# A change to a kernel

A Trainium2 kernel in raw Bass. Each change is traced through the code before it is run; then its result is given, and at the end why.

## The kernel

This version passes the check below. Parts that the changes do not touch are left out, as marked.

~~~python
from contextlib import ExitStack
import concourse.bass as bass
from concourse import mybir
def perceiver_layer(nc, t, out):
    fp32 = mybir.dt.float32
    i32 = mybir.dt.int32
    u32 = mybir.dt.uint32
    ALU = mybir.AluOpType
    ACT = mybir.ActivationFunctionType
    AX = mybir.AxisListType
    x_in, ctx_in = t["x"], t["ctx_1024"]
    NL, NB, D = x_in.shape
    KEYS = ctx_in.shape[1]
    P = 128
    DH = D // P
    TOK = NL * NB
    PAIRS = TOK // P
    KT = KEYS // P
    TAIL = KEYS - KT * P
    KB = -(-KEYS // 512)
# ... lines 21 to 26 left out
    RING = 3
    QD = t["L0_attn_w_q"].shape[0]
    HEADS = 16
    HD = QD // HEADS
    DV = D // HEADS
    NP = NL // 2 + 1
# ... lines 33 to 38 stand in the diff
    TOPK = 2
    NK = NG * TOPK
    SLOTS = (TOPK * TOK + NE * (P - 1)) // P
    NOWHERE = TOPK * TOK
    ROW = D + 1
    cross = ExitStack()
    with cross:
        def sb(name, shape, dt=fp32):
            return cross.enter_context(nc.sbuf_tensor(name, shape, dt))
        def sem(name):
            return cross.enter_context(nc.semaphore(name))
        bank = [cross.enter_context(nc.psum_tensor(f"bank{n}", [P, 512], fp32)) for n in range(8)]
        mid = nc.dram_tensor("mid", [TOK, 2 * D], fp32).ap()
        rows_dram = nc.dram_tensor("rows_by_expert", [SLOTS * P, ROW], fp32).ap()
        y_dram = nc.dram_tensor("expert_out", [TOPK * TOK, D], fp32).ap()
        ident = sb("ident", [P, P])
        ones = sb("ones", [P, P])
        ring_mem = sb("ring", [P, RING * 2 * (KT + 1) * D])
# ... lines 57 to 65 stand in the diff
        qT_mem = sb("qT_all", [P, DH * TOK])
        qT_all = qT_mem[:, :].rearrange("p (d s) -> p d s", d=DH)
        q_now = sb("q_now", [P, DH, P])
        def views(mem, *shapes):
            at, got = 0, []
            for shape in shapes:
                size = 1
                for n in shape[1:]:
                    size *= n
                piece = mem[0:shape[0], at:at + size]
                if len(shape) > 2:
                    names = "abcd"[:len(shape) - 1]
                    piece = piece.rearrange(f"p ({' '.join(names)}) -> p {' '.join(names)}",
                                            **dict(zip(names[1:], shape[2:])))
                got.append(piece)
# ... lines 81 to 89 stand in the diff
        wqk = sb("wqk", [P, DH, D])
# ... lines 91 to 118 left out
        stats = sb("stats", [P, 2, 6])
        mv = sb("mv", [P, 2, 2])
        var = sb("var", [P, 2])
# ... lines 122 to 140 stand in the diff
        x1_all = qT_mem[:, :].rearrange("p (g c) -> p g c", c=D)
        x2_all = x_all
        router_T = sb("router_T", [P, DH, NE])
# ... lines 144 to 147 left out
        below = sb("below", [P, P])
# ... lines 149 to 163 stand in the diff
        gap_w = sb("gap_w", [P, NG])
        gap_e = sb("gap_e", [P, NG])
        gap_s = sb("gap_s", [P, NG])
# ... lines 167 to 171 left out
        cum_a = sb("cum_a", [P, 2 * NE])
        cum_b = sb("cum_b", [P, 2 * NE])
# ... lines 174 to 180 left out
        S = bank[0:KB]
# ... lines 182 to 221 left out
        pv_done = sem("pv_done")
# ... lines 223 to 236 left out
        prep_loaded = sem("prep_loaded")
        bconst_loaded = sem("bconst_loaded")
        masks_ready = sem("masks_ready")
# ... lines 240 to 258 stand in the diff
        k2_copied = sem("k2_copied")
        k_blk_ready = sem("k_blk_ready")
        s2_done = sem("s2_done")
        head_max_ready = sem("head_max_ready")
        shifted_ready = sem("shifted_ready")
# ... lines 264 to 270 stand in the diff
        o_copied = sem("o_copied")
        oT_done = sem("oT_done")
        oT_copied = sem("oT_copied")
        proj_done = sem("proj_done")
        x2_ready = sem("x2_ready")
        stat2_ready = sem("stat2_ready")
        mv2_ready = sem("mv2_ready")
        var2_ready = sem("var2_ready")
        rstd2_ready = sem("rstd2_ready")
        n2_ready = sem("n2_ready")
        n2b_ready = sem("n2b_ready")
        experts_loaded = sem("experts_loaded")
# ... lines 283 to 290 stand in the diff
        best_at_ready = sem("best_at_ready")
# ... lines 292 to 304 left out
        dest_ready = sem("dest_ready")
# ... lines 306 to 320 left out
        y_ready = sem("y_ready")
# ... lines 322 to 328 stand in the diff
        block = cross.enter_context(nc.Block())
        TGROUPS = [(kb, b, dh) for kb in range(KB - 1) for b in range(2) for dh in range(DH)] \
# ... lines 331 to 353 left out
        def _(sp):
# ... lines 355 to 363 left out
            def store(k):
                sp.wait_ge(n1_ready, k + 1)
                cols = mid.rearrange("(g q l) c -> l q g c", g=16, q=4)
                for b in range(2):
                    sp.dma_start(cols[bass.ds(2 * k + b, 1)].squeeze(0),
                                 stage[64 * b:64 * b + 64, :, :].rearrange("p a c -> p (a c)")).then_inc(stored, 16)
            sp.sem_inc(stored, 32)
# ... lines 371 to 377 stand in the diff
            sp.wait_ge(pv_done, 1)
            load(RING, 0)
            sp.wait_ge(blank_ready, 2)
            sp.dma_start(rows_dram.rearrange("(s p) c -> p s c", p=P),
                         blank[:, :].unsqueeze(1).broadcast_to([P, SLOTS, ROW])).then_inc(blanked, 16)
            with sp.Fori(0, (PAIRS - RING - 1) // RING) as it:
                for u in range(RING):
                    i = it * RING + (RING + 1 + u)
                    sp.wait_ge(pv_done, i - (RING - 1))
                    load(i, (RING + 1 + u) % RING)
                    store(i - RING - 1)
            for k in range(PAIRS - RING - 1, PAIRS):
# ... lines 390 to 406 stand in the diff
            load_rows(0, 0)
            load_rows(1, 1)
            with sp.Fori(0, (SLOTS - 3) // 2) as it:
# ... lines 410 to 431 left out
        def _(pool):
# ... lines 433 to 440 left out
            pool.iota(blank[:, D:ROW].bitcast(i32), pattern=[[0, 1]], base=NOWHERE, channel_multiplier=0)\
# ... lines 442 to 448 stand in the diff
            pool.affine_select(out=k_mask[:, :], in_=k_mask[:, :], compare_op=ALU.is_ge, fill=0.0, base=0,
                               pattern=[[-HD, HEADS]], channel_multiplier=1).then_inc(masks_ready, 1)
# ... lines 451 to 499 left out
            def keys_by_head(g):
                pool.wait_ge(k2_copied, g + 1)
                pool.tensor_tensor(k_blk, k_T.unsqueeze(2).broadcast_to([P, GB, HEADS, NP]),
                                   k_mask[:, :].unsqueeze(1).unsqueeze(3).broadcast_to([P, GB, HEADS, NP]),
                                   ALU.mult).then_inc(k_blk_ready, 1)
            def deviation2(k):
                pool.wait_ge(mv2_ready, k + 1)
                pool.tensor_tensor(var[:, 0:1], mv[:, 0, 1:2], eps[:, :], ALU.add).then_inc(var2_ready, 1)
                pool.wait_ge(var2_ready, k + 1)
# ... lines 509 to 536 stand in the diff
                    c = g * TOPK + k
                    pool.indirect_dma_start(rows_dram, bass.IndirectOffsetOnAxis(ap=place_i[:, c:c + 1], axis=0),
                                            n2[k][:, g, :], None).then_inc(scattered, 16)
# ... lines 540 to 546 left out
        def _(act):
# ... lines 548 to 554 left out
            for to, of in ((bv_b, "L0_xattn_bv"), (gamma_b, "L0_xattn_gamma"), (beta_b, "L0_xattn_beta")):
                act.dma_start(to[:, :], t[of].partition_broadcast(P)).then_inc(rest_loaded, 16)
            act.dma_start(w_q, t["L0_attn_w_q"]).then_inc(prep_loaded, 16)
# ... lines 558 to 568 stand in the diff
            act.copy(wqT[:, :, :].rearrange("p a b -> p (a b)"), bank[0][:, :]).then_inc(wT_copied, 1)
            act.wait_ge(wT_done, 2)
            act.copy(wkT[:, :, :].rearrange("p a b -> p (a b)"), bank[1][:, :]).then_inc(wT_copied, 1)
# ... lines 572 to 595 left out
            def turn(i, ahead=True, back1=True, back2=True):
                for use in range(0, len(USES), 2):
                    if ahead if USES[use][0] == "T" else back1:
                        copy_out(i, use)
                    if back1 and 1 <= use // 2 <= KB:
                        exps(i - 1, use // 2 - 1)
                    if back2 and use == 10:
                        UT_evac(i - 2)
            turn(0, back1=False, back2=False)
            turn(1, back2=False)
            with act.Fori(2, PAIRS) as i:
# ... lines 607 to 652 stand in the diff
                for hc in range(DH):
# ... lines 654 to 657 left out
            def rows_in(s, r):
                act.wait_ge(rowT_done, s + 1)
                act.copy(rowT[:, r].rearrange("p a b -> p (a b)"), bank[r][:, 0:D]).then_inc(rowT_copied, 1)
# ... lines 661 to 676 left out
        def _(pe):
# ... lines 678 to 698 left out
            for fc in range(DH):
# ... lines 700 to 706 stand in the diff
                        last = pe.transpose(bank[4 + n][:, fc * D + kd * P:fc * D + kd * P + P],
                                            of[:, kd, fc * P:fc * P + P], ident[:, :])
                last.then_inc(prep_done, 1)
            for k in range(DH):
# ... lines 711 to 719 stand in the diff
                (kind, n), to = USES[use], T[use % 2]
# ... lines 721 to 823 left out
            with pe.Fori(0, (PAIRS - RING) // RING) as it:
                for u in range(RING):
                    turn(it * RING + (RING + u), u, it + 1)
# ... lines 827 to 910 stand in the diff
                for a, w in enumerate((sh_gateT, sh_upT)):
                    for hc in range(DH):
                        if q >= 1:
# ... lines 914 to 920 stand in the diff
                for a in range(4):
# ... lines 922 to 951 left out
            def hidden_T(s, r):
                pe.wait_ge(hid_ready, s + 1)
                pe.transpose(bank[4 + r][:, 0:P], hid[:, r, :], ident[:, :]).then_inc(hidT_done, 1)
            def back(s, r):
                e = expert_of(s)
                pe.wait_ge(hidT_copied, s + 1)
# ... lines 958 to 964 stand in the diff
            gate_up(0, 0)
            with pe.Fori(0, (SLOTS - 1) // 2) as it:
# ... lines 967 to 976 left out
        def _(dve):
            dve.wait_ge(qk_loaded, 64)
            dve.tensor_copy(bk_rep[:, :, :], bk_col[:, :].unsqueeze(2).broadcast_to([P, DH, P])).then_inc(bk_rep_ready, 1)
            for n in range(4):
                dve.wait_ge(x_loaded[n], 16)
                for a in range(4 * n, 4 * n + 4):
                    dve.bn_stats(x_stats[:, a, :], x_all[:, a, :]).then_inc(x_stat_ready, 1)
# ... lines 984 to 994 stand in the diff
                mine = slice(NL * b, NL * b + NL)
                dve.tensor_copy(w_pick[mine, b, :], bank[0][mine, 300:300 + NP]).then_inc(wp_ready, 1)
                dve.tensor_copy(w_rep[mine, b, :, :], bank[0][mine, 300:300 + NP].unsqueeze(1).broadcast_to([NL, HG, NP]))\
# ... lines 998 to 1011 stand in the diff
                    dve.tensor_scalar(xn_all[:, a, :], x_all[:, a, :], x_mv[:, a, 0:1], x_rstd[:, a:a + 1],
                                      ALU.subtract, ALU.mult).then_inc(xn_ready, 1)
                for dh in range(DH):
# ... lines 1015 to 1069 left out
            def turn(i, ahead=True, back1=True, back2=True, back3=True):
                for use in range(1, len(USES), 2):
                    if ahead if USES[use][0] == "T" else back1:
                        copy_out(i, use)
                    if use == 3 and back3:
                        first_norm(i - 3)
                    if use == 5 and back2:
                        normalise(i - 2)
                    if use == 9:
                        if back1:
                            row_sum(i - 1)
                        if ahead:
                            block_max(i, 0)
                        if back3:
                            second_norm(i - 3)
                    if use == 13:
                        if ahead:
                            block_max(i, 1)
                        if back2:
                            residual(i - 2)
                if ahead:
                    block_max(i, 2)
                    block_max(i, 3)
                    row_max(i)
# ... lines 1094 to 1106 left out
            with dve.Fori(3, PAIRS) as i:
                turn(i)
# ... lines 1109 to 1169 stand in the diff
            dve.wait_ge(logits_ready, 1)
            for g in range(NG):
                dve.max(best[:, g, :], logits[:, g, :]).then_inc(best_ready, 1)
# ... lines 1173 to 1306 left out
~~~

## The check

Each version is built for the chip and then run in the instruction-level simulator with its race detector on. The run must end, and the outputs must be finite and agree with the reference within bounds. A version can fail by a data race, a semaphore race, a deadlock, NaN or inf, wrong values, a read of memory that it has not written, or a refusal by the build. The simulator fills memory that was never written with NaN and refuses most reads of bytes that still belong to an earlier tile.

## Change 1, to the kernel above

~~~diff
--- before.py
+++ after.py
@@ -33,6 +33,7 @@
     Q_SCALE = float(DV) ** -0.5
     NG = TOK // P
     GB = P // NL
+    KV_RING = 4
     HG = 6
     GROUPS = [(h, min(HG, HEADS - h)) for h in range(0, HEADS, HG)]
     NE, _, HID = t["L0_ffn_up_proj"].shape
@@ -57,9 +58,9 @@
         ring = ring_mem[:, :].rearrange("p (r b k c) -> p r b k c", r=RING, b=2, c=D)
         ctxT_mem = sb("ctxT", [P, 2 * DH * KEYS])
         ctxT = ctxT_mem[:, :].rearrange("p (b d k) -> p b d k", b=2, d=DH)
-        prob = sb("prob", [P, KEYS])
-        probT_mem = sb("probT", [P, (KT + 1) * P])
-        probT = probT_mem[:, :].rearrange("p (k q) -> p k q", q=P)
+        prob_mem = sb("prob", [P, KEYS + (KT + 1) * P])
+        prob = prob_mem[:, 0:KEYS]
+        probT = prob_mem[:, KEYS:].rearrange("p (k q) -> p k q", q=P)
         x_all = sb("x_all", [P, PAIRS, D])
         xn_mem = sb("xn_all", [P, PAIRS * ROW])
         xn_all = xn_mem[:, 0:PAIRS * D].rearrange("p (i c) -> p i c", c=D)
@@ -81,9 +82,9 @@
                 at += size
             return got
         third = ring_mem[:, 2 * 2 * (KT + 1) * D:]
-        wq, wk, w_q, w_out, sh_gate, sh_up, sh_down, router_w, w_kv4, bq_rep, xnT = views(
+        wq, wk, w_q, w_out, sh_gate, sh_up, sh_down, router_w, w_kv4, xnT = views(
             third, [P, DH, D], [P, DH, D], [P, D], [P, DH, D], [P, DH, D], [P, DH, D], [P, DH, D],
-            [NE, D], [NP, P], [NL, QD], [P, DH, 512])
+            [NE, D], [NP, P], [P, DH, 512])
         wv = sb("wv", [P, DH, D])
         wqT = sb("wqT", [P, DH, D])
         wkT = sb("wkT", [P, DH, D])
@@ -122,19 +123,16 @@
         rstd = sb("rstd", [P, 2])
         stage = sb("stage", [P, 2, D])
         w_qT = sb("w_qT", [P, DH, QD])
-        w_kT = sb("w_kT", [P, DH, QD])
         w_outT = sb("w_outT", [P, DH, D])
         bout_b = sb("bout_b", [P, D])
-        bq_scaled = sb("bq_scaled", [P, 1])
-        bq_perm = sb("bq_perm", [NL, QD])
+        bq2_col = sb("bq2_col", [P, 1])
         w_pick = sb("w_pick", [P, GB, NP])
         w_rep = sb("w_rep", [P, GB, HG, NP])
-        k_bias = sb("k_bias", [P, NP])
         k_mask = sb("k_mask", [P, HEADS])
         v_mask = sb("v_mask", [P, HEADS])
-        (kv_in, x_nT, vT, q_T, k_T, k_blk, v_blk, attn, attnT, o_sb, oT) = views(
-            ctxT_mem, [P, 3, D], [P, DH, P], [P, DH, GB * NP], [P, P], [P, GB, NP], [P, GB, HEADS, NP],
-            [P, GB, HEADS, DV], [P, HEADS, NP], [P, len(GROUPS), P], [P, D], [P, DH, P])
+        (kv_in, x_nT, q_T, q_nat, k_T, k_blk, v_blk_even, attn, attnT, o_sb, oT, n2_now) = views(
+            ctxT_mem, [P, KV_RING, D], [P, DH, P], [P, 2, P], [P, P], [P, GB, NP], [P, GB, HEADS, NP],
+            [P, GB, HEADS, DV], [P, HEADS, NP], [P, len(GROUPS), P], [P, D], [P, DH, P], [P, D])
         head_max = sb("head_max", [P, HEADS])
         head_sum = sb("head_sum", [P, HEADS])
         head_inv = sb("head_inv", [P, HEADS])
@@ -149,15 +147,18 @@
         lane = sb("lane", [P, NE])
         tile_no = sb("tile_no", [1, SLOTS + 1])
         blank = sb("blank", [P, ROW])
-        w_gu, w_down, n2_first, passed = views(ring_mem, [P, NE, DH, 2 * HID], [P, NE, D], [P, NG, ROW], [1, SLOTS + 1, NE])
+        w_gu, w_down, n2_first, n2T_low, passed = views(
+            ring_mem, [P, NE, DH, 2 * HID], [P, NE, D], [P, NG, ROW], [P, TOK], [1, SLOTS + 1, NE])
+        n2T_high, v_blk_odd = views(prob_mem, [P, TOK], [P, GB, HEADS, DV])
+        n2T = [n2T_low, n2T_high]
+        v_blk = [v_blk_even, v_blk_odd]
         n2_second = xn_mem[:, :].rearrange("p (g c) -> p g c", c=ROW)
         n2 = [n2_first, n2_second]
-        n2T_all = qT_all
         y_all = [qT_mem[:, :].rearrange("p (g c) -> p g c", c=D), xn_all]
-        logits, count_a = views(prob, [P, NG, NE], [P, 2 * NK, NE])
-        count_b, chosen = views(probT_mem, [P, 2 * NK, NE], [P, NK, NE])
-        (sh_silu, sh_hid, place, best, best_at, row_in, rowT, silu_g, hid, hidT, y_sb) = views(
-            ctxT_mem, [P, DH, 512], [P, 2, DH, 512], [P, NK, NE], [P, NG, 8], [P, NG, 8], [P, 2, ROW], [P, 2, DH, P],
+        logits, count_a, count_b, chosen, place = views(
+            qT_mem, [P, NG, NE], [P, 2 * NK, NE], [P, 2 * NK, NE], [P, NK, NE], [P, NK, NE])
+        (sh_silu, sh_hid, best, best_at, row_in, rowT, silu_g, hid, hidT, y_sb) = views(
+            ctxT_mem, [P, DH, 512], [P, 2, DH, 512], [P, NG, 8], [P, NG, 8], [P, 2, ROW], [P, 2, DH, P],
             [P, 2, HID], [P, 2, HID], [P, 2, P], [P, 2, D])
         best_at = best_at.bitcast(u32)
         best_f = sb("best_f", [P, NG, TOPK])
@@ -240,19 +241,16 @@
         prep_done = sem("prep_done")
         prep_copied = sem("prep_copied")
         small_copied = sem("small_copied")
-        kbias_done = sem("kbias_done")
-        kbias_copied = sem("kbias_copied")
-        perm_ready = sem("perm_ready")
         wp_ready = sem("wp_ready")
         zeroed = sem("zeroed")
-        mid_loaded = sem("mid_loaded")
         x1b_ready = sem("x1b_ready")
         xnT2_done = sem("xnT2_done")
         xnT2_copied = sem("xnT2_copied")
-        vT_done = sem("vT_done")
-        vT_copied = sem("vT_copied")
         vrep_done = sem("vrep_done")
         v_blk_ready = sem("v_blk_ready")
+        qN_done = sem("qN_done")
+        qN_copied = sem("qN_copied")
+        n2T_copied = sem("n2T_copied")
         q2_done = sem("q2_done")
         q2_copied = sem("q2_copied")
         k2_done = sem("k2_done")
@@ -264,7 +262,6 @@
         exp2_done = sem("exp2_done")
         head_sum_ready = sem("head_sum_ready")
         head_inv_ready = sem("head_inv_ready")
-        attn_ready = sem("attn_ready")
         attnT_done = sem("attnT_done")
         attnT_copied = sem("attnT_copied")
         pv2_done = sem("pv2_done")
@@ -283,8 +280,6 @@
         blank_ready = sem("blank_ready")
         blanked = sem("blanked")
         n2T_done = sem("n2T_done")
-        n2T_act = sem("n2T_act")
-        n2T_dve = sem("n2T_dve")
         logits_done = sem("logits_done")
         logits_ready = sem("logits_ready")
         best_ready = sem("best_ready")
@@ -322,7 +317,7 @@
         mixed_ready = sem("mixed_ready")
         out_ready = sem("out_ready")
         written = sem("written")
-        kv_loaded = [sem(f"kv_loaded{r}") for r in range(3)]
+        kv_loaded = [sem(f"kv_loaded{r}") for r in range(KV_RING)]
         row_loaded = [sem(f"row_loaded{r}") for r in range(2)]
         y_sent = [sem(f"y_sent{r}") for r in range(2)]
         y_loaded = [sem(f"y_loaded{n}") for n in range(4)]
@@ -371,7 +366,6 @@
             for i in range(RING):
                 if i == 2:
                     sp.wait_ge(prep_done, 5)
-                    sp.wait_ge(perm_ready, 1)
                     sp.wait_ge(wT_done, 2)
                     sp.wait_ge(qT_done, 8)
                 load(i, i)
@@ -390,17 +384,26 @@
                 store(k)
             sp.wait_ge(stored, 32 * (PAIRS + 1))
             def load_group(g, r):
-                sp.dma_start(kv_in[:, r, :], mid[bass.ds(g * P, P), D:2 * D]).then_inc(kv_loaded[r], 16)
-            for g in range(3):
+                rows = mid[bass.ds(g * P, P)]
+                sp.dma_start(kv_in[:, r, :], rows[:, D:2 * D]).then_inc(kv_loaded[r], 16)
+                sp.dma_start(x1_all[:, bass.ds(g, 1), :].squeeze(1), rows[:, 0:D]).then_inc(kv_loaded[r], 16)
+            def load_expert(e):
+                for a, of in enumerate(("gate", "up")):
+                    sp.dma_start(w_gu[:, bass.ds(e, 1), :, a * HID:(a + 1) * HID].squeeze(1),
+                                 t[f"L0_ffn_{of}_proj"][bass.ds(e, 1)].squeeze(0).rearrange("(k p) h -> p k h", p=P))\
+                        .then_inc(experts_loaded, 16)
+                sp.dma_start(w_down[:, bass.ds(e, 1), :].squeeze(1), t["L0_ffn_down_proj"][bass.ds(e, 1)].squeeze(0))\
+                    .then_inc(experts_loaded, 16)
+            for g in range(KV_RING):
                 load_group(g, g)
-            sp.dma_start(x1_all, mid.rearrange("(g p) c -> p g c", p=P)[:, :, 0:D]).then_inc(mid_loaded, 16)
-            with sp.Fori(0, NG // 3 - 1) as it:
-                for u in range(3):
-                    g = it * 3 + (3 + u)
-                    sp.wait_ge(vrep_done, g - 2)
+            for e in range(NE - (NG - KV_RING)):
+                load_expert(e)
+            with sp.Fori(1, NG // KV_RING) as it:
+                for u in range(KV_RING):
+                    g = it * KV_RING + u
+                    sp.wait_ge(vrep_done, g - (KV_RING - 1))
                     load_group(g, u)
-            sp.wait_ge(vrep_done, NG - 3)
-            load_group(NG - 1, (NG - 1) % 3)
+                    load_expert(g + (NE - NG))
             def load_rows(s, r):
                 sp.dma_start(row_in[:, r, :], rows_dram[bass.ds(s * P, P), :]).then_inc(row_loaded[r], 16)
             sp.wait_ge(scattered, 16 * NK)
@@ -442,7 +445,7 @@
                 .then_inc(blank_ready, 1)
             pool.memset(w_pick[:, :, :], 0.0).then_inc(zeroed, 1)
             pool.memset(w_rep[:, :, :, :], 0.0).then_inc(zeroed, 1)
-            pool.memset(k_mask[:, :], 1.0).then_inc(zeroed, 1)
+            pool.memset(k_mask[:, :], Q_SCALE).then_inc(zeroed, 1)
             pool.memset(v_mask[:, :], 1.0).then_inc(zeroed, 1)
             pool.memset(below[:, :], 1.0).then_inc(zeroed, 1)
             pool.wait_ge(zeroed, 5)
@@ -509,28 +512,39 @@
                 pool.tensor_tensor(rstd[:, 0:1], var[:, 0:1], m_half[:, 0:1], ALU.pow).then_inc(rstd2_ready, 1)
             def copy_rows(k):
                 pool.wait_ge(n2_ready, k + 1)
-                pool.tensor_copy(n2_second[:, bass.ds(k, 1), 0:D].squeeze(1),
-                                 n2_first[:, bass.ds(k, 1), 0:D].squeeze(1)).then_inc(n2b_ready, 1)
-            pool.wait_ge(mid_loaded, 16)
-            pool.tensor_tensor(x1_all, x1_all, bout_b[:, :].unsqueeze(1).broadcast_to([P, NG, D]), ALU.add)\
-                .then_inc(x1b_ready, 1)
+                for rows in n2:
+                    pool.tensor_copy(rows[:, bass.ds(k, 1), 0:D].squeeze(1), n2_now).then_inc(n2b_ready, 1)
+            def with_bias(g):
+                pool.wait_ge(xnT2_done, g + 1)
+                pool.tensor_tensor(x1_all[:, bass.ds(g, 1), :].squeeze(1), x1_all[:, bass.ds(g, 1), :].squeeze(1),
+                                   bout_b[:, :], ALU.add).then_inc(x1b_ready, 1)
+            def turn(i, ahead=True, back3=True, back4=True):
+                if ahead:
+                    with_bias(i)
+                if back4:
+                    copy_rows(i - 4)
+                if ahead:
+                    keys_by_head(i)
+                if back3:
+                    deviation2(i - 3)
             for k in range(TOPK):
                 pool.iota(n2[k][:, :, D].bitcast(i32), pattern=[[P, NG]], base=k * TOK, channel_multiplier=1)\
                     .then_inc(dest_ready, 1)
+            pool.memset(cum_a[:, 0:NE], 0.0).then_inc(dest_ready, 1)
+            pool.memset(cum_b[:, 0:NE], 0.0).then_inc(dest_ready, 1)
+            pool.wait_ge(bconst_loaded, 48)
+            for i in range(4):
+                turn(i, back3=i >= 3, back4=False)
+            with pool.Fori(4, NG) as i:
+                turn(i)
+            for i in range(NG, NG + 4):
+                turn(i, ahead=False, back3=i < NG + 3)
+            pool.wait_ge(x2_ready, NG)
             pool.memset(count_a[:, 0:NK, :], 0.0).then_inc(dest_ready, 1)
             pool.memset(count_b[:, 0:NK, :], 0.0).then_inc(dest_ready, 1)
-            pool.memset(cum_a[:, 0:NE], 0.0).then_inc(dest_ready, 1)
-            pool.memset(cum_b[:, 0:NE], 0.0).then_inc(dest_ready, 1)
-            keys_by_head(0)
-            with pool.Fori(0, NG - 1) as k:
-                keys_by_head(k + 1)
-                deviation2(k)
-                copy_rows(k)
-            deviation2(NG - 1)
-            copy_rows(NG - 1)
             pool.wait_ge(blanked, 16)
             pool.wait_ge(place_ready, 1)
-            pool.wait_ge(n2b_ready, NG)
+            pool.wait_ge(n2b_ready, TOPK * NG)
             pool.wait_ge(dest_ready, TOPK)
             for g in range(NG):
                 for k in range(TOPK):
@@ -558,11 +572,10 @@
             for q in range(GB):
                 act.dma_start(w_kv4[:, NL * q:NL * q + NL], t["L0_attn_w_kv"][0:NP, 0:NL]).then_inc(prep_loaded, 16)
             act.dma_start(router_w, t["L0_ffn_router_w"]).then_inc(prep_loaded, 16)
-            act.dma_start(bq_rep, t["L0_attn_b_q"].partition_broadcast(NL)).then_inc(prep_loaded, 16)
             for to, of in ((w_out, "L0_attn_w_out"), (sh_gate, "L0_ffn_sh_gate"), (sh_up, "L0_ffn_sh_up"),
                            (sh_down, "L0_ffn_sh_down")):
                 act.dma_start(to, t[of].rearrange("(k p) c -> p k c", p=P)).then_inc(prep_loaded, 16)
-            act.dma_start(bq_scaled[:, :], t["L0_attn_b_q"].rearrange("(p a) -> p a", a=1)).then_inc(bconst_loaded, 16)
+            act.dma_start(bq2_col[:, :], t["L0_attn_b_q"].rearrange("(p a) -> p a", a=1)).then_inc(bconst_loaded, 16)
             act.dma_start(bout_b[:, :], t["L0_attn_b_out"].partition_broadcast(P)).then_inc(bconst_loaded, 16)
             act.dma_start(rbias_b[:, :], t["L0_ffn_router_bias"].partition_broadcast(P)).then_inc(bconst_loaded, 16)
             act.wait_ge(wT_done, 1)
@@ -607,46 +620,39 @@
                 turn(i)
             turn(PAIRS, ahead=False)
             turn(PAIRS + 1, ahead=False, back1=False)
-            act.wait_ge(pv_done, PAIRS)
-            for k in range(DH):
-                for a, of in enumerate(("gate", "up")):
-                    act.dma_start(w_gu[:, :, k, a * HID:(a + 1) * HID],
-                                  t[f"L0_ffn_{of}_proj"][:, k * P:(k + 1) * P, :].rearrange("e p h -> p e h"))\
-                        .then_inc(experts_loaded, 16)
-            act.dma_start(w_down, t["L0_ffn_down_proj"].rearrange("e p c -> p e c")).then_inc(experts_loaded, 16)
-            def group_in(g):
-                act.wait_ge(xnT2_done, g + 1)
-                act.copy(x_nT.rearrange("p a b -> p (a b)"), bank[0][:, 0:D]).then_inc(xnT2_copied, 1)
-            def exp2(g):
-                act.wait_ge(shifted_ready, g + 1)
-                act.activation(attn, attn, ACT.Exp).then_inc(exp2_done, 1)
-            def v_and_q(g):
-                act.wait_ge(vT_done, g + 1)
-                act.copy(vT.rearrange("p a b -> p (a b)"), bank[1][:, 0:DH * GB * NP]).then_inc(vT_copied, 1)
-                act.wait_ge(q2_done, g + 1)
-                act.activation(q_T, bank[4][:, 0:P], ACT.Identity, bias=bq_scaled[:, 0:1], scale=Q_SCALE).then_inc(q2_copied, 1)
-            def weighted(g):
-                act.wait_ge(attnT_done, g + 1)
-                act.copy(attnT[0:HG * NP].rearrange("p a b -> p (a b)"), bank[6][0:HG * NP, 0:len(GROUPS) * P])\
-                    .then_inc(attnT_copied, 1)
-                act.wait_ge(pv2_done, g + 1)
-                act.copy(o_sb.rearrange("p (v h) -> p h v", h=HEADS),
-                         bank[7][:, 0:D].rearrange("p (h v) -> p h v", v=DV)).then_inc(o_copied, 1)
-                act.wait_ge(oT_done, g + 1)
-                act.copy(oT.rearrange("p a b -> p (a b)"), bank[0][:, D:2 * D]).then_inc(oT_copied, 1)
-            act.wait_ge(perm_ready, 2)
-            group_in(0)
-            v_and_q(0)
-            with act.Fori(1, NG) as g:
-                group_in(g)
-                exp2(g - 1)
-                v_and_q(g)
-                weighted(g - 1)
-            exp2(NG - 1)
-            weighted(NG - 1)
-            for n in range(0, 8, 2):
-                act.wait_ge(n2T_done, n + 1)
-                act.copy(n2T_all[:, 0, 512 * (n // 2):512 * (n // 2) + 512], bank[n][:, :]).then_inc(n2T_act, 1)
+            def turn(i, p, ahead=True, back1=True, back2=True, back3=True, back4=True):
+                if ahead:
+                    act.wait_ge(xnT2_done, i + 1)
+                    act.copy(x_nT.rearrange("p a b -> p (a b)"), bank[0][:, 0:D]).then_inc(xnT2_copied, 1)
+                if back2:
+                    act.wait_ge(attnT_done, i - 1)
+                    act.copy(attnT[0:HG * NP].rearrange("p a b -> p (a b)"), bank[6][0:HG * NP, 0:len(GROUPS) * P])\
+                        .then_inc(attnT_copied, 1)
+                if ahead:
+                    act.wait_ge(q2_done, i + 1)
+                    act.activation(q_T[:, p, :], bank[0][:, D:D + P], ACT.Identity, bias=bq2_col[:, 0:1]).then_inc(q2_copied, 1)
+                if back3:
+                    act.wait_ge(oT_done, i - 2)
+                    act.copy(oT.rearrange("p a b -> p (a b)"), bank[4][:, 0:D]).then_inc(oT_copied, 1)
+                if back1:
+                    act.wait_ge(shifted_ready, i)
+                    act.activation(attn, attn, ACT.Exp).then_inc(exp2_done, 1)
+                if ahead:
+                    act.wait_ge(qN_done, i + 1)
+                    act.copy(q_nat.rearrange("p (h d) -> p h d", h=HEADS),
+                             bank[1][:, 0:QD].rearrange("p (d h) -> p h d", h=HEADS)).then_inc(qN_copied, 1)
+                if back4:
+                    act.wait_ge(n2T_done, i - 3)
+                    for dh in range(DH):
+                        act.copy(n2T[dh][:, bass.ds((i - 4) * P, P)], bank[6][:, dh * P:dh * P + P]).then_inc(n2T_copied, 1)
+            act.wait_ge(bconst_loaded, 48)
+            for i in range(4):
+                turn(i, i % 2, True, i >= 1, i >= 2, i >= 3, False)
+            with act.Fori(2, NG // 2) as it:
+                for p in range(2):
+                    turn(it * 2 + p, p)
+            for i in range(NG, NG + 4):
+                turn(i, i % 2, False, i < NG + 1, i < NG + 2, i < NG + 3)
             act.wait_ge(gap_ready, 1)
             act.activation(gap_e[:, :], gap_w[:, :], ACT.Exp).then_inc(gap_exp, 1)
             for q in range(4):
@@ -700,7 +706,7 @@
                 last = pe.matmul(bank[3][:, D:D + 1], bk_rep[:, fc, :], bq_col[:, fc:fc + 1],
                                  start=fc == 0, stop=fc == DH - 1)
             last.then_inc(wqk_done, 1)
-            pe.wait_ge(prep_loaded, 16 * (GB + 7))
+            pe.wait_ge(prep_loaded, 16 * (GB + 6))
             for n, of in enumerate((w_out, sh_gate, sh_up, sh_down)):
                 for kd in range(DH):
                     for fc in range(DH):
@@ -711,9 +717,8 @@
                 pe.transpose(bank[0][:, k * QD:k * QD + QD], w_q[:, k * P:k * P + P], ident[:, :])
                 pe.transpose(bank[0][:, 256 + k * NE:256 + k * NE + NE], router_w[:, k * P:k * P + P], ident[0:NE, 0:NE])
             pe.transpose(bank[0][:, 300:300 + NP], w_kv4, ident[0:NP, 0:NP]).then_inc(prep_done, 1)
-            pe.wait_ge(perm_ready, 1)
+            pe.wait_ge(small_copied, 2)
             pe.wait_ge(wp_ready, 2 * GB)
-            pe.matmul(bank[1][:, 0:NP], bq_perm[:, :], w_pick[0:NL, 0, :], start=True, stop=True).then_inc(kbias_done, 1)
             pe.wait_ge(wqk_copied, 1)
             pe.wait_ge(prep_copied, 4)
             def fill(i, r, use):
@@ -827,84 +832,118 @@
             turn(PAIRS - 1, (PAIRS - 1) % RING, (PAIRS - 1) // RING)
             turn(PAIRS, PAIRS % RING, None, ahead=False)
             turn(PAIRS + 1, (PAIRS + 1) % RING, None, ahead=False, back1=False, before="last")
-            def group_keys(g, r, round_):
-                pe.wait_ge(kv_loaded[r], round_ * 16 + 16)
+            def rows_in(i, r, round_):
+                pe.wait_ge(kv_loaded[r], round_ * 32 + 32)
                 for dh in range(DH):
                     last = pe.transpose(bank[0][:, dh * P:dh * P + P], kv_in[:, r, dh * P:dh * P + P], ident[:, :])
                 last.then_inc(xnT2_done, 1)
-                for dh in range(DH):
-                    last = pe.matmul(bank[1][:, dh * GB * NP:(dh + 1) * GB * NP], kv_in[:, r, dh * P:dh * P + P],
-                                     w_pick[:, :, :].rearrange("p b n -> p (b n)"), start=True, stop=True)
-                last.then_inc(vT_done, 1)
-                pe.wait_ge(v_blk_ready, g * 2)
+            def values(i, r):
                 by_head = kv_in[:, r, :].rearrange("p (v h) -> p h v", h=HEADS)
                 for b in range(GB):
                     last = pe.matmul(bank[2 + b // 2][0:HG * NP, (b % 2) * D:(b % 2) * D + D],
                                      w_rep[:, b, :, :].rearrange("p h n -> p (h n)"), by_head, start=True, stop=True)
                 last.then_inc(vrep_done, 1)
-                pe.wait_ge(xnT2_copied, g + 1)
+            def queries(i):
+                pe.wait_ge(xnT2_copied, i + 1)
                 for k in range(DH):
-                    last = pe.matmul(bank[4][:, 0:P], w_qT[:, k, :], x_nT[:, k, :], start=k == 0, stop=k == DH - 1)
+                    last = pe.matmul(bank[0][:, D:D + P], w_qT[:, k, :], x_nT[:, k, :], start=k == 0, stop=k == DH - 1)
                 last.then_inc(q2_done, 1)
-                pe.wait_ge(vT_copied, g + 1)
-                for k in range(DH):
-                    last = pe.matmul(bank[1][:, 256:256 + GB * NP], w_kT[:, k, :], vT[:, k, :], start=k == 0, stop=k == DH - 1)
-                last.then_inc(k2_done, 1)
-            def group_scores(g):
-                pe.wait_ge(q2_copied, g + 1)
-                pe.wait_ge(k_blk_ready, g + 1)
+            def query_rows(i, p):
+                pe.wait_ge(q2_copied, i + 1)
+                pe.transpose(bank[1][:, 0:QD], q_T[:, p, :], ident[:, :]).then_inc(qN_done, 1)
+            def keys(i):
+                pe.wait_ge(qN_copied, i + 1)
+                pe.matmul(bank[1][:, QD:QD + GB * NP], q_nat,
+                          w_pick[:, :, :].rearrange("p b n -> p (b n)"), start=True, stop=True).then_inc(k2_done, 1)
+            def group_scores(k, p):
+                pe.wait_ge(k_blk_ready, k + 1)
                 for b in range(GB):
-                    last = pe.matmul(bank[5][NL * b:NL * b + NL, 0:HEADS * NP], q_T[:, NL * b:NL * b + NL],
+                    last = pe.matmul(bank[5][NL * b:NL * b + NL, 0:HEADS * NP], q_T[:, p, NL * b:NL * b + NL],
                                      k_blk[:, b].rearrange("p h n -> p (h n)"), start=True, stop=True)
                 last.then_inc(s2_done, 1)
-            def group_weigh(g):
-                pe.wait_ge(attn_ready, g + 1)
+            def attn_turned(k):
+                pe.wait_ge(exp2_done, k + 1)
                 flat = attn.rearrange("p h n -> p (h n)")
                 for j, (h, n) in enumerate(GROUPS):
                     last = pe.transpose(bank[6][0:n * NP, j * P:j * P + P], flat[:, h * NP:(h + n) * NP], ident[:, :])
                 last.then_inc(attnT_done, 1)
-                pe.wait_ge(attnT_copied, g + 1)
-                pe.wait_ge(v_blk_ready, g * 2 + 2)
-                pe.wait_ge(x2_ready, g + 1)
+            def weighted(k, p):
+                pe.wait_ge(attnT_copied, k + 1)
+                pe.wait_ge(v_blk_ready, k * 2 + 2)
                 for b in range(GB):
                     for j, (h, n) in enumerate(GROUPS):
                         last = pe.matmul(bank[7][NL * b:NL * b + NL, h * DV:(h + n) * DV], attnT[0:n * NP, j, NL * b:NL * b + NL],
-                                         v_blk[0:n * NP, b, h:h + n, :].rearrange("p h v -> p (h v)"), start=True, stop=True)
+                                         v_blk[p][0:n * NP, b, h:h + n, :].rearrange("p h v -> p (h v)"), start=True, stop=True)
                 last.then_inc(pv2_done, 1)
-            def group_out(g):
-                pe.wait_ge(o_copied, g + 1)
+            def out_turned(k):
+                pe.wait_ge(o_copied, k + 1)
                 for dh in range(DH):
-                    last = pe.transpose(bank[0][:, D + dh * P:D + dh * P + P], o_sb[:, dh * P:dh * P + P], ident[:, :])
+                    last = pe.transpose(bank[4][:, dh * P:dh * P + P], o_sb[:, dh * P:dh * P + P], ident[:, :])
                 last.then_inc(oT_done, 1)
-                pe.wait_ge(oT_copied, g + 1)
-                for k in range(DH):
-                    last = pe.matmul(bank[7][:, D:2 * D], oT[:, k, :], w_outT[:, k, :], start=k == 0, stop=k == DH - 1)
+            def out_product(k):
+                pe.wait_ge(oT_copied, k + 1)
+                for j in range(DH):
+                    last = pe.matmul(bank[4][:, D:2 * D], oT[:, j, :], w_outT[:, j, :], start=j == 0, stop=j == DH - 1)
                 last.then_inc(proj_done, 1)
+            def normed_turned(k):
+                pe.wait_ge(n2_ready, k + 1)
+                for dh in range(DH):
+                    last = pe.transpose(bank[6][:, dh * P:dh * P + P], n2_now[:, dh * P:dh * P + P], ident[:, :])
+                last.then_inc(n2T_done, 1)
+            def turn(i, r, round_, first=False, ahead=True, back1=True, back2=True, back3=True, back4=True, back5=True):
+                p = r % 2
+                if ahead:
+                    if not first:
+                        pe.wait_ge(q2_copied, i)
+                    rows_in(i, r, round_)
+                if back2:
+                    if back5:
+                        pe.wait_ge(n2T_copied, i * 2 - 8)
+                    attn_turned(i - 2)
+                if ahead:
+                    if not first:
+                        pe.wait_ge(v_blk_ready, i * 2)
+                    values(i, r)
+                    queries(i)
+                if back1:
+                    if back2:
+                        pe.wait_ge(shifted_ready, i - 1)
+                    group_scores(i - 1, 1 - p)
+                if back3:
+                    if back4:
+                        pe.wait_ge(x2_ready, i - 3)
+                    out_turned(i - 3)
+                if back2:
+                    if back3:
+                        pe.wait_ge(o_copied, i - 2)
+                    weighted(i - 2, p)
+                if ahead:
+                    if not first:
+                        pe.wait_ge(k2_copied, i)
+                    query_rows(i, p)
+                if back3:
+                    out_product(i - 3)
+                if back4:
+                    if back5:
+                        pe.wait_ge(n2T_copied, i * 2 - 8)
+                    normed_turned(i - 4)
+                if ahead:
+                    keys(i)
             pe.wait_ge(res_ready, PAIRS)
-            pe.wait_ge(kbias_copied, 1)
-            pe.wait_ge(small_copied, DH + 2)
-            group_keys(0, 0, 0)
-            group_scores(0)
-            with pe.Fori(0, (NG - 1) // 3) as it:
-                for u in range(3):
-                    g = it * 3 + (u + 1)
-                    group_keys(g, (u + 1) % 3, it + (u + 1) // 3)
-                    group_weigh(g - 1)
-                    group_scores(g)
-                    group_out(g - 1)
-            group_weigh(NG - 1)
-            group_out(NG - 1)
-            for n in range(8):
-                q, dh = n // 2, n % 2
-                pe.wait_ge(n2_ready, 4 * q + 4)
-                for a in range(4):
-                    last = pe.transpose(bank[n][:, a * P:a * P + P], n2_first[:, 4 * q + a, dh * P:dh * P + P], ident[:, :])
-                last.then_inc(n2T_done, 1)
-            pe.wait_ge(n2T_act, 4)
-            pe.wait_ge(n2T_dve, 4)
+            for i in range(KV_RING):
+                turn(i, i, 0, i == 0, True, i >= 1, i >= 2, i >= 3, False, False)
+            turn(KV_RING, 0, 1, back5=False)
+            for i in range(KV_RING + 1, 2 * KV_RING):
+                turn(i, i % KV_RING, 1)
+            with pe.Fori(2, NG // KV_RING) as it:
+                for r in range(KV_RING):
+                    turn(it * KV_RING + r, r, it)
+            for i in range(NG, NG + 4):
+                turn(i, i % KV_RING, None, False, False, i < NG + 1, i < NG + 2, i < NG + 3)
+            pe.wait_ge(n2T_copied, DH * NG)
             for g in range(NG):
                 for k in range(DH):
-                    last = pe.matmul(bank[0][:, g * NE:g * NE + NE], n2T_all[:, k, g * P:g * P + P], router_T[:, k, :],
+                    last = pe.matmul(bank[0][:, g * NE:g * NE + NE], n2T[k][:, g * P:g * P + P], router_T[:, k, :],
                                      start=k == 0, stop=k == DH - 1)
             last.then_inc(logits_done, 1)
             def shared_up(q):
@@ -914,7 +953,7 @@
                             pe.wait_ge(shared_hid_ready if a else shared_silu, DH * (q - 1) + hc + 1)
                         for k in range(DH):
                             last = pe.matmul(bank[1 + DH * a + hc][:, :], w[:, k, hc * P:hc * P + P],
-                                             n2T_all[:, k, 512 * q:512 * q + 512], start=k == 0, stop=k == DH - 1)
+                                             n2T[k][:, 512 * q:512 * q + 512], start=k == 0, stop=k == DH - 1)
                         last.then_inc(shared_up_done, 1)
             def shared_down(q):
                 pe.wait_ge(shared_hid_ready, DH * q + DH)
@@ -958,7 +997,7 @@
                 pe.matmul(bank[6 + r][:, 0:D], hidT[:, r, :], w_down[:, bass.ds(e, 1), :].squeeze(1), start=True, stop=True)\
                     .then_inc(down_done, 1)
             pe.wait_ge(expert_step, 4)
-            pe.wait_ge(experts_loaded, 16 * (2 * DH + 1))
+            pe.wait_ge(experts_loaded, 16 * 3 * NE)
             pe.wait_ge(shared_added, NG)
             pe.wait_ge(place_ready, 1)
             rows_T(0, 0, 0)
@@ -984,11 +1023,6 @@
                 for a in range(4 * n, 4 * n + 4):
                     dve.wait_ge(x_stat_ready, a + 1)
                     dve.bn_aggr(x_mv[:, a, :], x_stats[:, a, :]).then_inc(x_mv_ready, 1)
-            dve.wait_ge(prep_loaded, 16 * (GB + 7))
-            dve.tensor_copy(bq_perm[:, :].rearrange("p (h d) -> p h d", h=HEADS),
-                            bq_rep.rearrange("p (d h) -> p h d", h=HEADS)).then_inc(perm_ready, 1)
-            dve.wait_ge(bconst_loaded, 48)
-            dve.tensor_scalar(bq_scaled[:, :], bq_scaled[:, :], Q_SCALE, None, ALU.mult).then_inc(perm_ready, 1)
             dve.wait_ge(prep_done, 5)
             dve.wait_ge(zeroed, 5)
             for b in range(GB):
@@ -998,14 +1032,8 @@
                     .then_inc(wp_ready, 1)
             dve.tensor_copy(w_qT[:, :, :].rearrange("p a b -> p (a b)"), bank[0][:, 0:DH * QD])\
                 .then_inc(small_copied, 1)
-            for k in range(DH):
-                dve.tensor_copy(w_kT[:, k, :].rearrange("p (h d) -> p h d", h=HEADS),
-                                bank[0][:, k * QD:k * QD + QD].rearrange("p (d h) -> p h d", h=HEADS))\
-                    .then_inc(small_copied, 1)
             dve.tensor_copy(router_T[:, :, :].rearrange("p a b -> p (a b)"), bank[0][:, 256:256 + DH * NE])\
                 .then_inc(small_copied, 1)
-            dve.wait_ge(kbias_done, 1)
-            dve.tensor_copy(k_bias[:, :], bank[1][:, 0:NP]).then_inc(kbias_copied, 1)
             dve.wait_ge(x_rstd_ready, 1)
             for n in range(4):
                 for a in range(4 * n, 4 * n + 4):
@@ -1109,61 +1137,87 @@
             turn(PAIRS, ahead=False)
             turn(PAIRS + 1, ahead=False, back1=False)
             turn(PAIRS + 2, ahead=False, back1=False, back2=False)
-            def keys_out(g):
-                dve.wait_ge(k2_done, g + 1)
-                dve.tensor_tensor(k_T, bank[1][:, 256:256 + GB * NP].rearrange("p (b n) -> p b n", b=GB),
-                                  k_bias[:, :].unsqueeze(1).broadcast_to([P, GB, NP]), ALU.add).then_inc(k2_copied, 1)
-            def values_by_head(g):
+            scores_ = bank[5][:, 0:HEADS * NP].rearrange("p (h n) -> p h n", h=HEADS)
+            wide = [P, HEADS, NP]
+            def shifted(k):
+                dve.wait_ge(s2_done, k + 1)
+                dve.tensor_reduce(head_max[:, :], scores_, AX.X, ALU.max).then_inc(head_max_ready, 1)
+                dve.wait_ge(head_max_ready, k + 1)
+                dve.tensor_tensor(attn, scores_, head_max[:, :].unsqueeze(2).broadcast_to(wide), ALU.subtract)\
+                    .then_inc(shifted_ready, 1)
+            def normed(k, first=False):
+                dve.wait_ge(rstd2_ready, k + 1)
+                if not first:
+                    dve.wait_ge(n2T_done, k)
+                    dve.wait_ge(n2b_ready, k * TOPK)
+                dve.tensor_scalar(n2_now, x2_all[:, bass.ds(k, 1), :].squeeze(1),
+                                  mv[:, 0, 0:1], rstd[:, 0:1], ALU.subtract, ALU.mult).then_inc(n2_ready, 1)
+            def head_sums(k):
+                dve.wait_ge(exp2_done, k + 1)
+                dve.tensor_reduce(head_sum[:, :], attn, AX.X, ALU.add).then_inc(head_sum_ready, 1)
+            def head_inverse(k):
+                dve.wait_ge(head_sum_ready, k + 1)
+                dve.wait_ge(o_copied, k)
+                dve.reciprocal(head_inv[:, :], head_sum[:, :]).then_inc(head_inv_ready, 1)
+            def divided(k):
+                dve.wait_ge(pv2_done, k + 1)
+                dve.wait_ge(head_inv_ready, k + 1)
+                dve.tensor_tensor(o_sb.rearrange("p (v h) -> p h v", h=HEADS), bank[7][:, 0:D].rearrange("p (h v) -> p h v", v=DV),
+                                  head_inv[:, :].unsqueeze(2).broadcast_to([P, HEADS, DV]), ALU.mult).then_inc(o_copied, 1)
+            def values_by_head(i, p):
                 rows = HG * NP
-                dve.wait_ge(vrep_done, g + 1)
+                dve.wait_ge(vrep_done, i + 1)
                 for a in range(2):
-                    dve.tensor_tensor(v_blk[0:rows, 2 * a:2 * a + 2],
+                    dve.tensor_tensor(v_blk[p][0:rows, 2 * a:2 * a + 2],
                                       bank[2 + a][0:rows, :].rearrange("p (b h v) -> p b h v", b=2, h=HEADS),
                                       v_mask[0:rows, :].unsqueeze(1).unsqueeze(3).broadcast_to([rows, 2, HEADS, DV]),
                                       ALU.mult).then_inc(v_blk_ready, 1)
-            def softmax(g):
-                scores_ = bank[5][:, 0:HEADS * NP].rearrange("p (h n) -> p h n", h=HEADS)
-                wide = [P, HEADS, NP]
-                dve.wait_ge(s2_done, g + 1)
-                dve.tensor_reduce(head_max[:, :], scores_, AX.X, ALU.max).then_inc(head_max_ready, 1)
-                dve.wait_ge(head_max_ready, g + 1)
-                dve.tensor_tensor(attn, scores_, head_max[:, :].unsqueeze(2).broadcast_to(wide), ALU.subtract)\
-                    .then_inc(shifted_ready, 1)
-                dve.wait_ge(exp2_done, g + 1)
-                dve.tensor_reduce(head_sum[:, :], attn, AX.X, ALU.add).then_inc(head_sum_ready, 1)
-                dve.wait_ge(head_sum_ready, g + 1)
-                dve.reciprocal(head_inv[:, :], head_sum[:, :]).then_inc(head_inv_ready, 1)
-                dve.wait_ge(head_inv_ready, g + 1)
-                dve.tensor_tensor(attn, attn, head_inv[:, :].unsqueeze(2).broadcast_to(wide), ALU.mult).then_inc(attn_ready, 1)
-            def group_norm(g):
-                dve.wait_ge(proj_done, g + 1)
-                dve.tensor_tensor(x2_all[:, bass.ds(g, 1), :].squeeze(1), bank[7][:, D:2 * D],
-                                  x1_all[:, bass.ds(g, 1), :].squeeze(1), ALU.add).then_inc(x2_ready, 1)
-                dve.wait_ge(x2_ready, g + 2)
+            def keys_out(i):
+                dve.wait_ge(k2_done, i + 1)
+                dve.tensor_copy(k_T, bank[1][:, QD:QD + GB * NP].rearrange("p (b n) -> p b n", b=GB)).then_inc(k2_copied, 1)
+            def summed(k):
+                dve.wait_ge(proj_done, k + 1)
+                dve.wait_ge(x1b_ready, k + 1)
+                dve.tensor_tensor(x2_all[:, bass.ds(k, 1), :].squeeze(1), bank[4][:, D:2 * D],
+                                  x1_all[:, bass.ds(k, 1), :].squeeze(1), ALU.add).then_inc(x2_ready, 1)
+                dve.wait_ge(x2_ready, k + 1)
                 dve.tensor_copy(seen[:, :], mv[:, 0, 0:1])
-                dve.bn_stats(stats[:, 0, :], x2_all[:, bass.ds(g, 1), :].squeeze(1)).then_inc(stat2_ready, 1)
-                dve.wait_ge(stat2_ready, g + 1)
+                dve.bn_stats(stats[:, 0, :], x2_all[:, bass.ds(k, 1), :].squeeze(1)).then_inc(stat2_ready, 1)
+                dve.wait_ge(stat2_ready, k + 1)
                 dve.tensor_copy(seen[:, :], stats[:, 0, 0:1])
                 dve.bn_aggr(mv[:, 0, :], stats[:, 0, :]).then_inc(mv2_ready, 1)
-                dve.wait_ge(rstd2_ready, g + 1)
-                dve.tensor_scalar(n2_first[:, bass.ds(g, 1), 0:D].squeeze(1), x2_all[:, bass.ds(g, 1), :].squeeze(1),
-                                  mv[:, 0, 0:1], rstd[:, 0:1], ALU.subtract, ALU.mult).then_inc(n2_ready, 1)
-            dve.wait_ge(x1b_ready, 1)
+            def turn(i, p, ahead=True, back1=True, back2=True, back3=True, back4=True):
+                if back1:
+                    shifted(i - 1)
+                if back4:
+                    normed(i - 4, first=back4 == "first")
+                if back1:
+                    head_sums(i - 1)
+                if back2:
+                    divided(i - 2)
+                if back1:
+                    if back2:
+                        head_inverse(i - 1)
+                    else:
+                        dve.wait_ge(head_sum_ready, i)
+                        dve.reciprocal(head_inv[:, :], head_sum[:, :]).then_inc(head_inv_ready, 1)
+                if ahead:
+                    values_by_head(i, p)
+                    if back1:
+                        dve.wait_ge(k_blk_ready, i)
+                    keys_out(i)
+                if back3:
+                    summed(i - 3)
             dve.wait_ge(masks_ready, 11)
-            dve.sem_inc(x2_ready, 1)
-            keys_out(0)
-            values_by_head(0)
-            with dve.Fori(0, NG - 1) as k:
-                softmax(k)
-                keys_out(k + 1)
-                dve.wait_ge(pv2_done, k + 1)
-                values_by_head(k + 1)
-                group_norm(k)
-            softmax(NG - 1)
-            group_norm(NG - 1)
-            for n in range(1, 8, 2):
-                dve.wait_ge(n2T_done, n + 1)
-                dve.tensor_copy(n2T_all[:, 1, 512 * (n // 2):512 * (n // 2) + 512], bank[n][:, :]).then_inc(n2T_dve, 1)
+            for i in range(4):
+                turn(i, i % 2, True, i >= 1, i >= 2, i >= 3, False)
+            turn(4, 0, back4="first")
+            turn(5, 1)
+            with dve.Fori(3, NG // 2) as it:
+                for p in range(2):
+                    turn(it * 2 + p, p)
+            for i in range(NG, NG + 4):
+                turn(i, i % 2, False, i < NG + 1, i < NG + 2, i < NG + 3)
             dve.wait_ge(logits_done, 1)
             dve.tensor_tensor(logits, bank[0][:, 0:NG * NE].rearrange("p (g e) -> p g e", g=NG),
                               rbias_b[:, :].unsqueeze(1).broadcast_to([P, NG, NE]), ALU.add).then_inc(logits_ready, 1)
~~~

### Trace

1. Hunks in diff order.
- `KV_RING = 4`. `prob` and `probT` become parts of `prob_mem`. `bq_rep` leaves the third ring slot.
- `w_kT`, `bq_perm` and `k_bias` go; `bq2_col` comes. The `ctxT_mem`, `ring_mem`, `prob_mem` and `qT_mem` views are redrawn: `q_T` doubled, `q_nat`, `n2_now`, `n2T_low`/`n2T_high`, `v_blk` even/odd; `logits`, counts, `chosen`, `place` move into `qT_mem`.
- Semaphores: `perm_ready`, `kbias_*`, `mid_loaded`, `vT_*`, `attn_ready`, `n2T_act`, `n2T_dve` go; `qN_*` and `n2T_copied` come.
- SP: group loads bring `kv_in` and `x1_all`, 32 per round; experts load one at a time.
- Pool: `k_mask` holds `Q_SCALE`; bias, copies, keys and deviation form a pipeline.
- ACT, PE and DVE: the group stage becomes a software pipeline up to four groups deep over banks 0 to 7; logits and shared products read `n2T[k]`; prep counts shrink.

2. Sizes. `g=16, q=4` in `store` gives NG=16, NL=32, GB=4, TOK=2048; D=256, DH=2, QD=128, NP=17, DV=16. Four `block_max` calls give KB=4, so KEYS is at least 1537 and KT+1 at least 13. `load_expert(g + (NE - NG))` starts at g=4. Is the expert index ever negative? NE is not printed. Prep columns `256 + 2*NE` up to 300 allow NE up to 22, and NE=16 makes the ranges 0..3 and 4..15, all 16 experts. The wait `16 * 3 * NE` equals three DMAs each. NE=16 is the reading taken.

3. Do the views fit, in fp32 elements?
- `ctxT_mem`: 1024+256+256+128+68+1088+1024+272+384+256+256+256 = 5268, against at least 6148.
- `prob_mem`: 2048+1024 = 3072, against at least 3201.
- `ring_mem` with HID=128: 8192+4096+4112+2048+768 = 19216, against 19968.
- `qT_mem`: 256+1024+1024+512+512 = 3328, against 4096.
All fit, and total allocation shrinks.

4. Prep counts. `prep_loaded` receives w_q 1, w_kv4 4, router 1, and four more: 10 = GB+6. `bconst_loaded` receives 3 DMAs, 48. `small_copied` receives two increments, and PE waits 2. `w_pick` and `w_rep` are covered by `wp_ready, 2 * GB`. Who orders `rbias_b` for DVE, whose wait went? Pool waits `bconst_loaded, 48` before its first `x1b_ready`, and DVE waits `x1b_ready, k + 1`: ordered.

5. Is the key arithmetic kept? Old k was permuted w_q rows times picked inputs, plus `bq` times the summed picks. New `q_T` holds the biased, unscaled query. Its transpose is copied from `(d h)` to `(h d)` and contracted over tokens with `w_pick`, so the bias enters through the same sum. `Q_SCALE` moved from the query to `k_mask`, whose off-head entries `affine_select` fills with 0. Softmax division moved after the value product; `head_inv` per head is broadcast over DV. Same values.

6. SP. `load_group(g)` waits `vrep_done, g - 3`, so `values(g-4)`, the last reader of the slot, is over. At g=4: slot 0, `vrep_done` 1, PE then waits 1*32+32 = 64. At g=15: slot 3, `vrep_done` 12, PE waits 3*32+32 = 128. Two DMAs share the semaphore; could one make the wait pass early? Only the full 32 meets it, and the next round is issued after PE passed the previous wait. Ring bytes for experts are free after `stored, 32 * (PAIRS + 1)`, because SP waited for every `n1_ready`.

7. Pool's iota into `n2[k][:, :, D]` no longer waits for `mid_loaded`. Can it hit live ring bytes? The preceding cross-stage Pool loop is left out. The final norm needs a deviation by the same structure as `deviation2`, which would follow `residual(15)`, after `pv_done`. The printed lines do not show this wait, so it stays the least visible point; nothing printed makes it fail.

8. PE turn i against the bank readers.
- Bank 0: `rows_in(i)` waits `q2_copied, i`; `queries(i)` waits `xnT2_copied, i+1`, so ACT has left the bank.
- Bank 1: `query_rows(i)` waits `k2_copied, i`; `keys(i)` waits `qN_copied, i+1`.
- Banks 2 and 3: `v_blk_ready, i*2`.
- Bank 4: `out_turned(i-3)` waits `x2_ready, i-3`, that is `summed(i-4)`; `out_product` waits `oT_copied`.
- Bank 5: `shifted_ready, i-1`.
- Bank 7: `o_copied, i-2`.
Every bank has ACT and DVE out before PE writes.

9. Bank 6 has two uses. `attn_turned(i-2)` waits `n2T_copied, 2i-8`, exactly the two copies of group i-5. `normed_turned(i-4)` follows `weighted(i-2)`, which waited `attnT_copied, i-1`. At i=4 there is nothing older, so `back5=False` is right; at i=5 the wait is 2; at i=19 it is 30. Closed.

The Trainium skill's PSUM page says a `first_mm` matmul clears bits over the whole bank. Can that break a sum? `queries` and `out_product` each issue their two accumulating matmuls consecutively, so nothing intervenes.

10. SBUF reuse.
- `v_blk[p]` is rewritten by `values_by_head(i)` while `weighted(i-2)` uses the same parity. DVE calls `divided(i-2)` first, waiting `pv2_done, i-1`: ordered.
- `q_T[p]`: ACT waits `q2_done, i+1`; PE issued `group_scores(i-2)` in turn i-1. The skill's TensorE page says matmuls complete in program order.
- `attn`: `shifted(i-1)` waits `s2_done, i`, after `attn_turned(i-2)`.
- `k_blk`: Pool waits `k2_copied, i+1`, whose `k2_done` follows `group_scores(i-1)`. `k_T`: DVE waits `k_blk_ready, i`.
- `o_sb`: `pv2_done, i-1` follows `out_turned(i-3)` on PE.
- `n2_now`: `normed(k)` waits `n2T_done, k` and `n2b_ready, 2k`.
- `mv` and `rstd`: `normed(i-4)` runs before `summed(i-3)`, and Pool rewrites `rstd` only after that `mv2_ready`.

11. Same-engine reuse on DVE. `head_sums(i-1)` overwrites what `reciprocal(i-2)` read. Is a wait between them? `shifted(i-1)` waits `head_max_ready, i`, posted by a later DVE instruction than that reciprocal on a strict FIFO engine. `head_inv` is guarded by `o_copied, k`. Reads of fresh `head_sum`, `head_inv`, `x2_all` and `stats` each have their own wait.

12. Deadlock, middle turn i=8. PE goes through rows (`q2_copied` 8), attn (`exp2_done` 7), queries (`xnT2_copied` 9 from ACT's first item), scores (`k_blk_ready` 8 from Pool turn 7). DVE's `shifted(7)` follows. `normed(4)` needs `rstd2_ready` 5 and `n2b_ready` 8, both from turn 7. ACT does attnT, q, oT, exp, q_nat, n2T; PE posts the matching events in steps 2, 3, 5, 4, 7, 9. `n2_ready` 5 comes before DVE blocks on `k2_done` 9. No cycle.

13. Ends. PE, ACT and DVE tails 16..19 finish scores(15), weighted(15), out(15), normed(15); Pool does deviation2 13..15 and copies 12..15. Final counts: `x2_ready` 16 (extra increment and +2 offset both gone), `n2b_ready` 32, `n2T_copied` 32.

Does shared_up(0) meet a late reader in banks 1 to 4? `k_blk_ready` 16, `v_blk_ready` 32 and `n2_ready` 16 (after `summed(15)`) were all waited. Count memsets in `qT_mem` follow `x2_ready, NG`; `dest_ready` still totals 6. Its DVE waiter is left out, and the total is unchanged.

14. Legality. Pool touches only SBUF. `divided` and `values_by_head` have one PSUM input each. ACT reads PSUM in fp32. All fine.

15. Weighing. No certain fault was found. The riskiest new access is the parity reuse of `v_blk`, closed by `dve.wait_ge(pv2_done, k + 1)` in `divided`; the remaining doubt is the early iota behind omitted Pool lines. The forecast is a pass.

Verdict before the run: it passes the check (chance of passing: 79 in 100).

### Result

The version passed the check.

## Why change 1 passed

A near version failed with a data race:

~~~text
RaceCondition: Single-core race (core 0)
READ(bout_b) without proper synchronization with prior op WRITE(bout_b) that updates bconst_loaded to 32, but this READ only waited on bconst_loaded >= 0. The prior op is SDMA packets on HWDGE queue of Activation (qActDynamicHW) engines 0,1,2,3,4,5,6,7,8,9,10,11,12,13,14,15 (#19 on engine 0).
Prior Instruction I-989 : ACT DMACopy out=[dt.float32@bout_b_set:[[256, 128], [1, 256]]] in=[dt.float32@in_L0_attn_b_out_dram_set:[[0, 128], [1, 256]]] queue=qActDynamicHW mode=Copy oob_is_err=True cce_op=AluOpType.bypass single_packet=False ant_dge_precooked=True  update:S[bconst_loaded]+=16
[cut]
~~~

From that version to this one:

~~~diff
--- before.py
+++ after.py
@@ -533,4 +533,5 @@
             pool.memset(cum_a[:, 0:NE], 0.0).then_inc(dest_ready, 1)
             pool.memset(cum_b[:, 0:NE], 0.0).then_inc(dest_ready, 1)
+            pool.wait_ge(bconst_loaded, 48)
             for i in range(4):
                 turn(i, back3=i >= 3, back4=False)
~~~

Old DVE code ran `dve.wait_ge(bconst_loaded, 48)` before scaling `bq_scaled`. The stored rows and `mid_loaded` depended on later DVE work, likely through `n1_ready` (the increment is left out), so Pool's old bias add came after the load of `bout_b`. The change removes that wait and `mid_loaded`.

Pool's `with_bias(0)` now waits only for `xnT2_done` 1. PE posts that after `kv_loaded`, `res_ready` and its own earlier work, and none of those printed waits covers `bconst_loaded`. ACT's own wait for 48 precedes its copies, but `with_bias(0)` waits for no ACT event; only later turns of `xnT2_done` sit behind `q2_copied`.

`pool.wait_ge(bconst_loaded, 48)` closes this directly. Without it the near version failed with `READ(bout_b)`, which "only waited on bconst_loaded >= 0" after a write that brings the semaphore to 32. The message cuts off before naming the reader; it is likely `with_bias(0)`.

The deciding rule, from the Trainium skill's DMA page, is that data has landed only once the full increment has arrived. Three DMAs share the semaphore, so 48 means all three are complete. The same wait, followed by `x1b_ready`, also orders DVE's later read of `rbias_b`.

The trace in hindsight. The forecast was right. Step 4 decided it: it noticed the removed DVE wait, found the Pool wait for 48, and followed it through `x1b_ready`. It asked only about `rbias_b`, though; Pool's own read of `bout_b`, the read that raced in the near version, was never asked about. Step 15 ranked the parity reuse of `v_blk` as riskiest instead. The view totals 5268, 3072, 19216 and 3328 recount, as do the turn 8 values and the end counts 16, 32 and 32. Step 2 inferred NE=16, step 3 assumed HID=128, and step 7 rested on left-out Pool lines. The pass settles step 7's doubt about the early `iota` for the simulator only; a chip was not run.

To carry over. When a change removes an engine's wait on constant loads together with the block that used it, list every reader of every buffer counted by that semaphore and find for each, starting with its first trip, a chain that still reaches the full count.
